# A change to a kernel

A Trainium2 kernel in Tile for eight cores. Each change is traced through the code before it is run; then its result is given, and at the end why.

## The inputs

From the reference program:

~~~python
kernel_name = 'mk_macaron_d1_jaxref_r8_394cdf'
~~~

The reference program's inputs, by name, type and shape, before any split over the cores:

~~~text
L0_attn_x: bfloat16 [8, 512, 256]
L0_attn_Wq: bfloat16 [256, 2048]
L0_attn_bq: bfloat16 [2048]
L0_attn_Wk: bfloat16 [256, 512]
L0_attn_bk: bfloat16 [512]
L0_attn_Wv: bfloat16 [256, 512]
L0_attn_bv: bfloat16 [512]
L0_attn_Wo: bfloat16 [2048, 256]
L0_attn_bo: bfloat16 [256]
L0_ffn_weight: bfloat16 [256, 256]
L0_ffn_bias: bfloat16 [256]
L0_ffn_ln_gamma: bfloat16 [256]
L0_ffn_ln_beta: bfloat16 [256]
~~~

## The kernel

This version passes the check below.

~~~python
import numpy as np
import ml_dtypes
import concourse.bass as bass
from concourse import mybir
from concourse.bass_isa import ReduceOp
from concourse.libnrt import Fabric, PhysicalAddress
from concourse.replica_groups import logical_to_physical_core_id
F32 = mybir.dt.float32
BF16 = mybir.dt.bfloat16
ACT = mybir.ActivationFunctionType
ALU = mybir.AluOpType
AX = mybir.AxisListType
S, E, NQ, NKV, HD = 512, 256, 16, 4, 128
WIN = 64
EPS = 1e-5
ENG = {mybir.EngineType.PE, mybir.EngineType.Activation, mybir.EngineType.DVE}
FT = True
REDO = (mybir.EngineType.PE, mybir.EngineType.Activation, mybir.EngineType.DVE, mybir.EngineType.Pool)
LOW, HIGH = 2.0 ** -49, 2.0 ** 56
GROUPS = [list(range(8))]
def input_shard_spec():
    return {"L0_attn_x": (("core_a", "core_b", "hbm"), None, None)}
def _tables():
    half = HD // 2
    freqs = 1.0 / 10000.0 ** (2.0 * np.arange(half, dtype=np.float64) / HD)
    ang = freqs[:, None] * np.arange(S, dtype=np.float64)[None, :]
    cos, sin = np.cos(ang), np.sin(ang)
    c2 = np.repeat(cos, 2, 0)
    s2 = np.repeat(sin, 2, 0)
    s2[1::2] *= -1.0
    kk = np.arange(128)[:, None]
    r = np.arange(64)[None, :]
    band = ((kk >= r) & (kk <= r + WIN)).astype(np.float64)
    first = band * (kk >= 64)
    masks = np.concatenate([first, band, band, band, band], 1)
    ident = np.eye(128)
    swap = np.zeros((128, 128))
    for p in range(128):
        swap[p ^ 1, p] = 1.0
    addm = np.where(masks[:, :320] > 0, 0.0, -1e30)
    return np.concatenate([c2, s2, masks, ident, swap, addm], 1).astype(ml_dtypes.bfloat16)
T_COS, T_SIN, T_MASK, T_ID, T_SW, T_ADD, T_N = 0, 512, 1024, 1344, 1472, 1600, 1920
def kernel(tc, ins, outs):
    nc = tc.nc
    out = outs[0]
    x_in = ins["L0_attn_x"]
    tabs_d = nc.inline_tensor(_tables(), name="tabs")
    from contextlib import ExitStack
    with ExitStack() as es:
        wp = es.enter_context(tc.sbuf_pool(name="weights", bufs=1))
        ap_ = es.enter_context(tc.sbuf_pool(name="acts", bufs=1))
        rp = es.enter_context(tc.sbuf_pool(name="rot", bufs=3))
        ps = es.enter_context(tc.psum_pool(name="psum", bufs=2))
        x_sb = wp.tile([128, 4, 256], BF16, name="x_sb")
        xr = x_in[0].rearrange("(i p) e -> p i e", p=128)
        fw = wp.tile([128, 2, 256], BF16, name="fw")
        tabs = wp.tile([128, T_N], BF16, name="tabs_sb")
        rows = wp.tile([20, 128], BF16, name="rows")
        gb = wp.tile([4, 128], BF16, name="gb")
        brow = wp.tile([1, 256], BF16, name="brow")
        bo_bc = wp.tile([128, 256], BF16, name="bo_bc")
        bv_bc = wp.tile([128, 512], BF16, name="bv_bc")
        wq = wp.tile([128, 2, 2048], BF16, name="wq")
        wk = wp.tile([128, 2, 512], BF16, name="wk")
        wv = wp.tile([128, 2, 512], BF16, name="wv")
        wo = wp.tile([128, 16, 256], BF16, name="wo")
        nc.sync.dma_start(out=fw[:], in_=ins["L0_ffn_weight"].rearrange("(c p) i -> p c i", p=128))
        nc.scalar.dma_start(out=x_sb[:, 0:2, :], in_=xr[:, 0:2, :])
        nc.sync.dma_start(out=gb[0:2, :], in_=ins["L0_ffn_ln_gamma"].rearrange("(c p) -> c p", p=128))
        nc.sync.dma_start(out=gb[2:4, :], in_=ins["L0_ffn_ln_beta"].rearrange("(c p) -> c p", p=128))
        nc.scalar.preload_act_table_set("natural_log_exp_and_others")
        nc.sync.dma_start(out=brow[:], in_=ins["L0_ffn_bias"].rearrange("(c n) -> c n", c=1))
        nc.sync.dma_start(out=x_sb[:, 2:4, :], in_=xr[:, 2:4, :])
        nc.sync.dma_start(out=wk[:], in_=ins["L0_attn_Wk"].rearrange("(c p) n -> p c n", p=128))
        nc.sync.dma_start(out=rows[0:16, :], in_=ins["L0_attn_bq"].rearrange("(h d) -> h d", d=128))
        nc.sync.dma_start(out=rows[16:20, :], in_=ins["L0_attn_bk"].rearrange("(h d) -> h d", d=128))
        nc.sync.dma_start(out=tabs[:, 0:T_MASK], in_=tabs_d[:, 0:T_MASK])
        wq_r = ins["L0_attn_Wq"].rearrange("(c p) n -> p c n", p=128)
        nc.sync.dma_start(out=wq[:, :, 0:512], in_=wq_r[:, :, 0:512])
        nc.sync.dma_start(out=tabs[:, T_MASK:T_ADD], in_=tabs_d[:, T_MASK:T_ADD])
        nc.sync.dma_start(out=wv[:], in_=ins["L0_attn_Wv"].rearrange("(c p) n -> p c n", p=128))
        for g in range(1, 4):
            nc.sync.dma_start(out=wq[:, :, g * 512:(g + 1) * 512], in_=wq_r[:, :, g * 512:(g + 1) * 512])
        wo_r = ins["L0_attn_Wo"].rearrange("(h p) n -> p h n", p=128)
        for g in range(2):
            nc.sync.dma_start(out=wo[:, g * 8:(g + 1) * 8, :], in_=wo_r[:, g * 8:(g + 1) * 8, :])
        swap = tabs[:, T_SW:T_SW + 128]
        ones = wp.tile([128, 128], BF16, name="ones")
        nc.gpsimd.memset(ones[:], 1.0)
        idt = wp.tile([128, 128], BF16, name="idt")
        nc.gpsimd.affine_select(out=idt[:], in_=ones[:], pattern=[[-1, 128]], compare_op=ALU.is_equal, fill=0.0, base=0, channel_multiplier=1)
        ident = idt[:]
        onesf = wp.tile([128, 128], F32, name="onesf")
        nc.vector.memset(onesf[:], 1.0)
        e1 = wp.tile([128, 3], F32, name="e1")
        nc.vector.memset(e1[:, 2:3], 2.0 ** -63)
        nc.vector.memset(e1[:, 0:1], EPS * EPS)
        nc.vector.memset(e1[:, 1:2], EPS)
        ones32 = wp.tile([128, 32], BF16, name="ones32")
        nc.vector.memset(ones32[:], 1.0)
        half = wp.tile([1, 128], BF16, name="half")
        nc.vector.memset(half[:], 0.5)
        nc.gpsimd.dma_start(out=bv_bc[:], in_=ins["L0_attn_bv"][:].partition_broadcast(128))
        nc.gpsimd.dma_start(out=bo_bc[:], in_=ins["L0_attn_bo"][:].partition_broadcast(128))
        nc.gpsimd.dma_start(out=tabs[:, T_ADD:T_N], in_=tabs_d[:, T_ADD:T_N])
        x1 = ap_.tile([128, 4, 256], F32, name="x1")
        x1b = ap_.tile([128, 4, 256], F32, name="x1b")
        x2 = ap_.tile([128, 4, 256], F32, name="x2")
        x2b = ap_.tile([128, 4, 256], F32, name="x2b")
        x3 = ap_.tile([128, 4, 256], BF16, name="x3")
        recv = [ap_.tile([128, 7, 256], BF16, name=f"recv{t}") for t in range(4)]
        xnT = ap_.tile([128, 2, S], BF16, name="xnT")
        krot = ap_.tile([128, NKV, 64 + S], BF16, name="krot")
        ksw = ap_.tile([128, NKV, 64 + S], BF16, name="ksw")
        nc.gpsimd.memset(krot[:, :, 0:64], 0.0)
        nc.gpsimd.memset(ksw[:, :, 0:64], 0.0)
        v_al = ap_.tile([128, 4, 512], BF16, name="v_al")
        v_sh = ap_.tile([128, 4, 512], BF16, name="v_sh")
        nc.gpsimd.memset(v_sh[0:64, 0, :], 0.0)
        stats = ap_.tile([128, 12, 6], F32, name="stats")
        mv = ap_.tile([128, 12, 2], F32, name="mv")
        rstd = ap_.tile([128, 12, 2], F32, name="rstd")
        t1h = [ap_.tile([128, NKV, 4, 256], BF16, name=f"t1h{h}") for h in range(2)]
        t2h = [ap_.tile([128, NKV, 4, 256], BF16, name=f"t2h{h}") for h in range(2)]
        otf = ap_.tile([128, NQ, 256], BF16, name="otf")
        chk = ap_.tile([128, 24], F32, name="chk")
        good = ap_.tile([128, 24], F32, name="good")
        goodb = ap_.tile([128, 2], BF16, name="goodb")
        flag = ap_.tile([1, 2], mybir.dt.int32, name="flag")
        warm = wp.tile([128, 8], BF16, name="warm")
        nc.gpsimd.partition_broadcast(warm[:], ones32[0:1, 0:8])
        def stat(stage, src, t):
            k = stage * 4 + t
            nc.vector.bn_stats(stats[:, k, :], src[:, t, :])
            nc.vector.bn_aggr(mv[:, k, :], stats[:, k, :])
        def scale(stage, t, double):
            k = stage * 4 + t
            nc.scalar.activation(rstd[:, k, 0:1], mv[:, k, 1:2], ACT.Ln, bias=e1[:, 0:1] if double else e1[:, 1:2], scale=1.0 + EPS if double else 1.0)
            nc.scalar.activation(rstd[:, k, 1:2], rstd[:, k, 0:1], ACT.Exp, scale=-0.5)
        def xhat(stage, src, t):
            k = stage * 4 + t
            xh = rp.tile([128, 256], BF16, name="xh")
            nc.vector.tensor_scalar(out=xh[:], in0=src[:, t, :], scalar1=mv[:, k, 0:1], scalar2=rstd[:, k, 1:2], op0=ALU.subtract, op1=ALU.mult)
            return xh
        def tpose(xh, dst, ptag):
            tp = ps.tile([128, 2, 128], BF16, name="tp", tag=ptag)
            for c in range(2):
                nc.tensor.transpose(tp[:, c, :], xh[:, c * 128:(c + 1) * 128], ident)
            nc.scalar.copy(dst, tp[:])
        def ends(stage, tiles, double):
            k, n = stage * 4 + tiles[0], len(tiles)
            nc.scalar.activation(rstd[:, k:k + n, 0], mv[:, k:k + n, 1], ACT.Ln, bias=e1[:, 0:1] if double else e1[:, 1:2], scale=1.0 + EPS if double else 1.0)
            nc.scalar.activation(rstd[:, k:k + n, 1], rstd[:, k:k + n, 0], ACT.Exp, scale=-0.5)
        xT = ap_.tile([128, 2, S], BF16, name="xT")
        nrm = ap_.tile([128, 4], F32, name="nrm")
        asum = wp.tile([128, 2], F32, name="asum")
        junk = wp.tile([128, 256], BF16, name="junk")
        thr = wp.tile([128, 3], F32, name="thr")
        wraw = wp.tile([128, 2, 256], BF16, name="wraw")
        gbT = wp.tile([128, 4], F32, name="gbT")
        betaB = wp.tile([128, 2, 128], BF16, name="betaB")
        pos = wp.tile([128, 2, 256], BF16, name="pos")
        nwT = wp.tile([128, 2, 256], BF16, name="nwT")
        wT = wp.tile([128, 2, 256], BF16, name="wT")
        cs = wp.tile([128, 256], F32, name="cs")
        fb = wp.tile([128, 256], F32, name="fb")
        bT = wp.tile([128, 20], F32, name="bT")
        G, Bt = {}, {}
        def x_T(t):
            tpose(x_sb[:, t, :], xT[:, :, t * 128:(t + 1) * 128], "o")
        def shift(t):
            nc.vector.tensor_scalar(out=nrm[:, t:t + 1], in0=mv[:, t, 0:1], scalar1=rstd[:, t, 1:2], scalar2=-1.0, op0=ALU.mult, op1=ALU.mult)
        def fb_mm(dst, last=True):
            nc.tensor.matmul(dst, half[:], brow[:], start=last, stop=False)
            for c in range(2):
                nc.tensor.matmul(dst, betaB[:, c, :], nwT[:, c, :], start=False, stop=(c == 1))
        def rest(t):
            G[t] = ps.tile([128, 256], F32, name="g", tag="q")
            nc.tensor.matmul(G[t][:], ident, x_sb[:, t, :], start=True, stop=False)
            fb_mm(G[t][:], last=False)
        def base(t):
            Bt[t] = rp.tile([128, 256], F32, name="Bt")
            nc.vector.scalar_tensor_tensor(out=Bt[t][:], in0=cs[:], scalar=nrm[:, t:t + 1], in1=G[t][:], op0=ALU.mult, op1=ALU.add)
        def main(t):
            f = ps.tile([128, 256], F32, name="f", tag="s")
            for c in range(2):
                nc.tensor.matmul(f[:], xT[:, c, t * 128:(t + 1) * 128], wT[:, c, :], start=(c == 0), stop=(c == 1))
            return f
        def join(t, f):
            nc.vector.scalar_tensor_tensor(out=x1[:, t, :], in0=f[:], scalar=rstd[:, t, 1:2], in1=Bt[t][:], op0=ALU.mult, op1=ALU.add)
        with tc.manual_schedule(engines=ENG):
            nc.vector.tensor_reduce(out=asum[:, 0:1], in_=fw[:, 0, :], axis=AX.X, op=ALU.add, apply_absolute_value=True)
            nc.scalar.activation(junk[:], fw[:, 1, :], ACT.Abs, accum_out=asum[:, 1:2])
            wraw_ps = ps.tile([128, 2, 256], BF16, name="wraw_ps", tag="s")
            for ic in range(2):
                for oc in range(2):
                    nc.tensor.transpose(wraw_ps[:, ic, oc * 128:(oc + 1) * 128], fw[:, oc, ic * 128:(ic + 1) * 128], ident)
            nc.scalar.copy(wraw[:], wraw_ps[:])
            tot = ps.tile([128, 2], F32, name="tot", tag="m", bufs=1)
            nc.tensor.matmul(tot[:], onesf[:], asum[:], start=True, stop=True)
            stat(0, x_sb, 0)
            stat(0, x_sb, 1)
            nc.vector.tensor_reduce(out=thr[:, 2:3], in_=tot[:], axis=AX.X, op=ALU.add)
            nc.vector.tensor_scalar(out=thr[:, 0:1], in0=thr[:, 2:3], scalar1=0.5 / 65536.0, scalar2=0.5 * EPS, op0=ALU.mult, op1=ALU.add)
            nc.vector.tensor_scalar(out=thr[:, 1:2], in0=thr[:, 2:3], scalar1=-0.5 / 65536.0, scalar2=-0.5 * EPS, op0=ALU.mult, op1=ALU.add)
            x_T(0)
            x_T(1)
            ends(0, (0, 1), True)
            nc.vector.tensor_scalar(out=pos[:], in0=wraw[:], scalar1=thr[:, 0:1], scalar2=None, op0=ALU.is_gt)
            nc.vector.scalar_tensor_tensor(out=nwT[:], in0=wraw[:], scalar=thr[:, 1:2], in1=pos[:], op0=ALU.is_lt, op1=ALU.subtract)
            gb_ps = ps.tile([128, 4], BF16, name="gb_ps", tag="m", bufs=1)
            nc.tensor.transpose(gb_ps[:], gb[:], ident[0:4, 0:4])
            nc.scalar.mul(gbT[:], gb_ps[:], -0.5)
            for c in range(2):
                nc.scalar.mul(betaB[:, c, :], onesf[:], gbT[:, 2 + c:3 + c])
            for c in range(2):
                nc.vector.tensor_scalar_mul(wT[:, c, :], nwT[:, c, :], gbT[:, c:c + 1])
            rest(0)
            f0 = main(0)
            cs_ps = ps.tile([128, 256], F32, name="cs_ps", tag="w", bufs=1)
            for c in range(2):
                nc.tensor.matmul(cs_ps[:], ones[:], wT[:, c, :], start=(c == 0), stop=(c == 1))
            nc.scalar.copy(cs[:], cs_ps[:])
            rest(1)
            f1 = main(1)
            shift(0)
            shift(1)
            base(0)
            join(0, f0)
            stat(1, x1, 0)
            scale(1, 0, False)
            base(1)
            join(1, f1)
            xh0 = xhat(1, x1, 0)
            tpose(xh0, xnT[:, :, 0:128], "o")
            stat(1, x1, 1)
            scale(1, 1, False)
            x_T(2)
            x_T(3)
            bT_ps = ps.tile([128, 20], BF16, name="bT_ps", tag="m", bufs=1)
            nc.tensor.transpose(bT_ps[:], rows[:], ident[0:20, 0:20])
            nc.scalar.copy(bT[:], bT_ps[:])
            xh1 = xhat(1, x1, 1)
            tpose(xh1, xnT[:, :, 128:256], "o")
            stat(0, x_sb, 2)
            stat(0, x_sb, 3)
            ends(0, (2, 3), True)
        def fb_make():
            fb_ps = ps.tile([128, 256], F32, name="fb_ps", tag="w", bufs=1)
            fb_mm(fb_ps[:])
            nc.scalar.copy(fb[:], fb_ps[:])
        cos_t = tabs[:, T_COS:T_COS + S]
        sin_t = tabs[:, T_SIN:T_SIN + S]
        wq_v = wq[:].rearrange("p c (h d) -> p c h d", d=HD)
        wk_v = wk[:].rearrange("p c (h d) -> p c h d", d=HD)
        def proj(w, h0, bcol, dst, tsl):
            for hh in range(2):
                qp = ps.tile([128, 2, 256], F32, name="qp", tag="q")
                for j in range(2):
                    for c in range(2):
                        nc.tensor.matmul(qp[:, j, :], w[:, c, h0 + 2 * hh + j], xnT[:, c, tsl], start=(c == 0), stop=(c == 1))
                for j in range(2):
                    k = 2 * hh + j
                    nc.scalar.activation(dst[:, k, :], qp[:, j, :], ACT.Identity, bias=bT[:, bcol + k:bcol + k + 1])
        def k_proj(hf):
            tsl = slice(hf * 256, hf * 256 + 256)
            kr = rp.tile([128, NKV, 256], BF16, name="qa")
            proj(wk_v, 0, 16, kr, tsl)
            u1 = rp.tile([128, NKV, 256], BF16, name="t1")
            u2 = rp.tile([128, NKV, 256], BF16, name="t2")
            for kh in range(2):
                hs = slice(2 * kh, 2 * kh + 2)
                nc.vector.tensor_mul(u1[:, hs], kr[:, hs], cos_t[:, None, tsl].to_broadcast([128, 2, 256]))
                nc.vector.tensor_mul(u2[:, hs], kr[:, hs], sin_t[:, None, tsl].to_broadcast([128, 2, 256]))
            return u1, u2
        def k_rot(hf, u):
            u1, u2 = u
            t0 = hf * 256
            for kh in range(2):
                hs = slice(2 * kh, 2 * kh + 2)
                kp2 = ps.tile([128, 2, 256], F32, name="kp2", tag="q")
                nc.tensor.matmul(kp2[:], ident, u1[:, hs, :], start=True, stop=False)
                nc.tensor.matmul(kp2[:], swap, u2[:, hs, :], start=False, stop=True)
                nc.scalar.copy(krot[:, hs, 64 + t0:64 + t0 + 256], kp2[:])
                for a in range(2):
                    b = 1 - a
                    nc.sync.dma_start(out=ksw[a::2, hs, 64 + t0:64 + t0 + 256], in_=krot[b::2, hs, 64 + t0:64 + t0 + 256])
        def v_proj(t, ptag):
            vp = ps.tile([128, 512], F32, name="vp", tag=ptag)
            for c in range(2):
                nc.tensor.matmul(vp[:], xnT[:, c, t * 128:(t + 1) * 128], wv[:, c, :], start=(c == 0), stop=(c == 1))
            nc.vector.tensor_add(v_al[:, t, :], vp[:], bv_bc[:])
            nc.sync.dma_start(out=v_sh[64:128, t, :], in_=v_al[0:64, t, :])
            if t < 3:
                nc.sync.dma_start(out=v_sh[0:64, t + 1, :], in_=v_al[64:128, t, :])
        T, PP, R, O = {}, {}, {}, {}
        wacc = {}
        def q_proj(s):
            hf, kv = divmod(s, 4)
            tsl = slice(hf * 256, hf * 256 + 256)
            qa = rp.tile([128, 4, 256], BF16, name="qa")
            proj(wq_v, kv * 4, kv * 4, qa, tsl)
            T[s] = qa, t1h[hf][:, kv], t2h[hf][:, kv]
        def q_rot(s, which):
            tsl = slice(s // 4 * 256, s // 4 * 256 + 256)
            tab = sin_t if which else cos_t
            nc.vector.tensor_mul(T[s][1 + which], T[s][0][:], tab[:, None, tsl].to_broadcast([128, 4, 256]))
        def scores(s):
            hf, kv = divmod(s, 4)
            t0 = hf * 256
            _, t1, t2 = T.pop(s)
            P = PP[s] = rp.tile([128, 4, 4, 64], BF16, name="P")
            sps = []
            for bh in range(2):
                sp = ps.tile([128, 2, 256], F32, name="sp", tag="s")
                sps.append(sp)
                for j in range(2):
                    b = 2 * bh + j
                    kb = t0 + b * 64
                    nc.tensor.matmul(sp[:, j, :], krot[:, kv, kb:kb + 128], t1[:, :, b * 64:b * 64 + 64], start=True, stop=False)
                    nc.tensor.matmul(sp[:, j, :], ksw[:, kv, kb:kb + 128], t2[:, :, b * 64:b * 64 + 64], start=False, stop=True)
                nc.scalar.activation(P[:, 2 * bh:2 * bh + 2], sp[:].rearrange("p b (h q) -> p b h q", h=4), ACT.Exp, scale=HD ** -0.5,
                                     accum_out=chk[:, 2 * s + bh:2 * s + bh + 1])
        def mask(s, bh):
            hf, kv = divmod(s, 4)
            Pv = PP[s][:, 2 * bh:2 * bh + 2]
            m0 = T_MASK + 64 * (2 * bh + (1 if hf else 0))
            mk = tabs[:, m0:m0 + 128].rearrange("p (b q) -> p b q", b=2)[:, :, None, :].to_broadcast([128, 2, 4, 64])
            nc.vector.tensor_mul(Pv, Pv, mk)
        def sums(s):
            P = PP[s]
            sm = ps.tile([128, 256], F32, name="sm", tag="m", bufs=1)
            for b in range(4):
                nc.tensor.matmul(sm[32 * b:32 * b + 32, :], ones32[:], P[:, b], start=True, stop=True, tile_position=(0, 32 * b))
            R4 = rp.tile([128, 256], BF16, name="R4")
            lns = rp.tile([128, 256], F32, name="lns")
            nc.scalar.activation(lns[:], sm[:], ACT.Ln, bias=e1[:, 2:3])
            nc.scalar.activation(R4[:], lns[:], ACT.Exp, scale=-1.0, accum_out=chk[:, 16 + s:17 + s])
            Rb = R[s] = rp.tile([128, 4, 256], BF16, name="Rb")
            for b in range(4):
                nc.gpsimd.partition_broadcast(Rb[:, b, :], R4[32 * b:32 * b + 1, :])
        def av(s, bh):
            hf, kv = divmod(s, 4)
            P = PP[s]
            op = ps.tile([128, 2, 256], F32, name="op", tag="o")
            for j in range(2):
                b = 2 * bh + j
                gb_ = hf * 4 + b
                vt = v_al if gb_ % 2 else v_sh
                nc.tensor.matmul(op[:, j, :], vt[:, gb_ // 2, kv * 128:(kv + 1) * 128], P[:, b], start=True, stop=True)
            return op
        def normalize(s, bh, op):
            if bh == 0:
                O[s] = rp.tile([128, 4, 256], BF16, name="OT")
            ov = O[s][:, :, bh * 128:(bh + 1) * 128].rearrange("p h (b q) -> p b h q", b=2)
            nc.vector.tensor_mul(ov, op[:].rearrange("p b (h q) -> p b h q", h=4), R[s][:, 2 * bh:2 * bh + 2, :].rearrange("p b (h q) -> p b h q", h=4))
        def outp(s):
            hf, kv = divmod(s, 4)
            OT = O.pop(s)
            if kv == 0:
                wacc[hf] = ps.tile([128, 2, 256], F32, name="wacc", tag="w", bufs=1)
            w = wacc[hf]
            for j in range(2):
                for h in range(4):
                    nc.tensor.matmul(w[:, j, :], OT[:, h, j * 128:(j + 1) * 128], wo[:, kv * 4 + h, :],
                                     start=(kv == 0 and h == 0 and j == 0), stop=(kv == 3 and h == 3), skip_group_check=True)
        x2T = ap_.tile([128, 2, S], BF16, name="x2T")
        def end_a(hf, w=None):
            w = wacc[hf] if w is None else w
            for j in range(2):
                t = 2 * hf + j
                nc.vector.tensor_add(x2[:, t, :], w[:, j, :], x1b[:, t, :])
                stat(2, x2, t)
                scale(2, t, True)
        def end_b(hf):
            for j in range(2):
                t = 2 * hf + j
                tpose(xhat(2, x2, t), x2T[:, :, t * 128:(t + 1) * 128], "q")
                nc.vector.tensor_add(x2b[:, t, :], x2[:, t, :], fb[:])
        def end_c(hf):
            for j in range(2):
                t = 2 * hf + j
                f = ps.tile([128, 256], F32, name="f", tag="q")
                for c in range(2):
                    nc.tensor.matmul(f[:], x2T[:, c, t * 128:(t + 1) * 128], wT[:, c, :], start=(c == 0), stop=(c == 1))
                nc.vector.tensor_add(x3[:, t, :], f[:], x2b[:, t, :])
        def judge(hf):
            nc.vector.tensor_scalar(out=good[:, 12 * hf:12 * hf + 8], in0=chk[:, 8 * hf:8 * hf + 8], scalar1=HIGH, scalar2=None, op0=ALU.is_le)
            nc.vector.tensor_scalar(out=good[:, 12 * hf + 8:12 * hf + 12], in0=chk[:, 16 + 4 * hf:20 + 4 * hf], scalar1=1.0 / LOW, scalar2=None, op0=ALU.is_le)
            nc.vector.tensor_reduce(out=goodb[:, hf:hf + 1], in_=good[:, 12 * hf:12 * hf + 12], axis=AX.X, op=ALU.min)
        def verdict(hf):
            cnt = ps.tile([1, 1], F32, name="cnt", tag="m", bufs=1)
            nc.tensor.matmul(cnt[:], ones32[:, 0:1], goodb[:, hf:hf + 1], start=True, stop=True)
            nc.vector.tensor_copy(flag[0:1, hf:hf + 1], cnt[:])
        def repair(hf, ops=None):
            fl = nc.values_load(flag[0:1, hf:hf + 1], engines=REDO)
            with tc.If(fl < 128, preferred_fallthrough_block=FT):
                redo(hf, ops)
        def redo(hf, ops):
            t0 = hf * 256
            for kv in range(NKV):
                sf = rp.tile([128, 4, 4, 64], F32, name="sf", bufs=1)
                for bh in range(2):
                    sp = ps.tile([128, 2, 256], F32, name="spf", tag="s")
                    for j in range(2):
                        b = 2 * bh + j
                        kb = t0 + b * 64
                        nc.tensor.matmul(sp[:, j, :], krot[:, kv, kb:kb + 128], t1h[hf][:, kv, :, b * 64:b * 64 + 64], start=True, stop=False)
                        nc.tensor.matmul(sp[:, j, :], ksw[:, kv, kb:kb + 128], t2h[hf][:, kv, :, b * 64:b * 64 + 64], start=False, stop=True)
                    a0 = T_ADD + 64 * (2 * bh + (1 if hf else 0))
                    am = tabs[:, a0:a0 + 128].rearrange("p (b q) -> p b q", b=2)[:, :, None, :].to_broadcast([128, 2, 4, 64])
                    nc.vector.tensor_add(sf[:, 2 * bh:2 * bh + 2], sp[:].rearrange("p b (h q) -> p b h q", h=4), am)
                sf2 = sf[:].rearrange("p b h q -> p (b h q)")
                red = rp.tile([128, 1024], F32, name="red", bufs=1)
                nc.gpsimd.partition_all_reduce(red[:], sf2, 128, ReduceOp.max)
                nc.vector.tensor_tensor(out=sf2, in0=sf2, in1=red[:], op=ALU.subtract)
                nc.scalar.activation(sf2, sf2, ACT.Exp, scale=HD ** -0.5)
                nc.gpsimd.partition_all_reduce(red[:], sf2, 128, ReduceOp.add)
                nc.vector.reciprocal(red[:], red[:])
                pf = rp.tile([128, 4, 256], BF16, name="pf", bufs=1)
                nc.vector.tensor_mul(pf[:].rearrange("p b x -> p (b x)"), sf2, red[:])
                for bh in range(2):
                    last = hf == 1 and kv == 3
                    op = ops[bh] if last else ps.tile([128, 2, 256], F32, name="opf", tag="q")
                    for j in range(2):
                        b = 2 * bh + j
                        gb_ = hf * 4 + b
                        vt = v_al if gb_ % 2 else v_sh
                        nc.tensor.matmul(op[:, j, :], vt[:, gb_ // 2, kv * 128:(kv + 1) * 128], pf[:, b], start=True, stop=True)
                    if not last:
                        ov = otf[:, 4 * kv:4 * kv + 4, bh * 128:(bh + 1) * 128].rearrange("p h (b q) -> p b h q", b=2)
                        nc.scalar.copy(ov, op[:].rearrange("p b (h q) -> p b h q", h=4))
            if hf == 1:
                nc.vector.memset(R[7][:], 1.0)
            w = wacc[hf]
            nh = 12 if hf else 16
            for j in range(2):
                for h in range(nh):
                    nc.tensor.matmul(w[:, j, :], otf[:, h, j * 128:(j + 1) * 128], wo[:, h, :], start=(h == 0 and j == 0), stop=(hf == 0 and h == nh - 1), skip_group_check=True)
        def send(cc, t):
            for arm in tc.SwitchCoreId([mybir.EngineType.Pool], n=128):
                r = arm.logical % 8
                if r == 0:
                    if t == 0:
                        cc.wait_entry_barrier(synchronizes=[])
                    cc.wait_inc(cc.sems[t], 3 * 16 + 4 * 8, acquire=[recv[t][:]])
                    continue
                tgt = PhysicalAddress.from_phys(logical_to_physical_core_id(arm.logical - r))
                pa = arm.pa
                mask_ = Fabric.Trn2.get_dma_mask(pa.rid, int(pa.se_id), tgt.rid, int(tgt.se_id))
                cc.remote_dma(recv[t][:, r - 1, :], x3[:, t, :], remote_sem=cc.sems[t],
                              pid=tgt.pnc, routing_id=tgt.rid, dma_engine_mask=mask_)
        def store(pid, tiles):
            with tc.If(pid == 0):
                for t in tiles:
                    nc.sync.dma_start(out=out[0, t * 128:(t + 1) * 128, :], in_=x3[:, t, :])
                for t in tiles:
                    nc.sync.dma_start(out=out[1:8, t * 128:(t + 1) * 128, :].rearrange("r p e -> p r e"), in_=recv[t][:])
        u = k_proj(0)
        q_proj(0)
        k_rot(0, u)
        q_rot(0, 0)
        q_rot(0, 1)
        v_proj(0, "o")
        v_proj(1, "o")
        q_proj(1)
        for t in (0, 1):
            nc.vector.tensor_add(x1b[:, t, :], x1[:, t, :], bo_bc[:])
        q_rot(1, 0)
        q_rot(1, 1)
        fb_make()
        for t in (2, 3):
            rest(t)
            f = main(t)
            shift(t)
            base(t)
            join(t, f)
        for t in (2, 3):
            stat(1, x1, t)
            scale(1, t, False)
        hold, fl = {}, {}
        with tc.collective(replica_groups=GROUPS, shared_outs=[r[:] for r in recv], sems=4) as cc:
            for s in range(8):
                scores(s)
                if s >= 1:
                    ops = [av(s - 1, 0), av(s - 1, 1)]
                if s == 0:
                    for t in (2, 3):
                        tpose(xhat(1, x1, t), xnT[:, :, t * 128:(t + 1) * 128], "o")
                if s < 6:
                    q_proj(s + 2)
                for bh in range(2):
                    mask(s, bh)
                    if s >= 1:
                        normalize(s - 1, bh, ops[bh])
                if s == 0:
                    hold["u"] = k_proj(1)
                if s == 1:
                    k_rot(1, hold["u"])
                    for t in (2, 3):
                        v_proj(t, "o")
                if s == 5:
                    end_b(0)
                sums(s)
                if s < 6:
                    q_rot(s + 2, 0)
                    q_rot(s + 2, 1)
                if s == 2:
                    for t in (2, 3):
                        nc.vector.tensor_add(x1b[:, t, :], x1[:, t, :], bo_bc[:])
                if s == 5:
                    end_c(0)
                if s >= 1:
                    outp(s - 1)
                if s == 4:
                    judge(0)
                    verdict(0)
                    repair(0)
                    end_a(0)
            judge(1)
            ops = [av(7, 0), av(7, 1)]
            verdict(1)
            repair(1, ops)
            send(cc, 0)
            send(cc, 1)
            normalize(7, 0, ops[0])
            normalize(7, 1, ops[1])
            outp(7)
            end_a(1)
            end_b(1)
            end_c(1)
            send(cc, 2)
            send(cc, 3)
        pid = nc.sync.partition_id()
        store(pid, [0, 1])
        store(pid, [2, 3])
~~~

## The check

Each version is built for the chip and then run in the instruction-level simulator with its race detector on. The run must end, and the outputs must be finite and agree with the reference within bounds. A version can fail by a data race, a semaphore race, a deadlock, NaN or inf, wrong values, a read of memory that it has not written, or a refusal by the build. The simulator fills memory that was never written with NaN and refuses most reads of bytes that still belong to an earlier tile. Tile gives a tile its slot at its first write; tiles of one tag take their slots in the order in which the code first writes them, while other ready work may be reordered; a deadlock over slots is found when the kernel is built.

## Change 1, to the kernel above

~~~diff
--- before.py
+++ after.py
@@ -90,6 +90,8 @@
         idt = wp.tile([128, 128], BF16, name="idt")
         nc.gpsimd.affine_select(out=idt[:], in_=ones[:], pattern=[[-1, 128]], compare_op=ALU.is_equal, fill=0.0, base=0, channel_multiplier=1)
         ident = idt[:]
+        heat = wp.tile([128, 512], BF16, name="heat")
+        nc.vector.memset(heat[:], 0.0)
         onesf = wp.tile([128, 128], F32, name="onesf")
         nc.vector.memset(onesf[:], 1.0)
         e1 = wp.tile([128, 3], F32, name="e1")
@@ -188,67 +190,6 @@
             return f
         def join(t, f):
             nc.vector.scalar_tensor_tensor(out=x1[:, t, :], in0=f[:], scalar=rstd[:, t, 1:2], in1=Bt[t][:], op0=ALU.mult, op1=ALU.add)
-        with tc.manual_schedule(engines=ENG):
-            nc.vector.tensor_reduce(out=asum[:, 0:1], in_=fw[:, 0, :], axis=AX.X, op=ALU.add, apply_absolute_value=True)
-            nc.scalar.activation(junk[:], fw[:, 1, :], ACT.Abs, accum_out=asum[:, 1:2])
-            wraw_ps = ps.tile([128, 2, 256], BF16, name="wraw_ps", tag="s")
-            for ic in range(2):
-                for oc in range(2):
-                    nc.tensor.transpose(wraw_ps[:, ic, oc * 128:(oc + 1) * 128], fw[:, oc, ic * 128:(ic + 1) * 128], ident)
-            nc.scalar.copy(wraw[:], wraw_ps[:])
-            tot = ps.tile([128, 2], F32, name="tot", tag="m", bufs=1)
-            nc.tensor.matmul(tot[:], onesf[:], asum[:], start=True, stop=True)
-            stat(0, x_sb, 0)
-            stat(0, x_sb, 1)
-            nc.vector.tensor_reduce(out=thr[:, 2:3], in_=tot[:], axis=AX.X, op=ALU.add)
-            nc.vector.tensor_scalar(out=thr[:, 0:1], in0=thr[:, 2:3], scalar1=0.5 / 65536.0, scalar2=0.5 * EPS, op0=ALU.mult, op1=ALU.add)
-            nc.vector.tensor_scalar(out=thr[:, 1:2], in0=thr[:, 2:3], scalar1=-0.5 / 65536.0, scalar2=-0.5 * EPS, op0=ALU.mult, op1=ALU.add)
-            x_T(0)
-            x_T(1)
-            ends(0, (0, 1), True)
-            nc.vector.tensor_scalar(out=pos[:], in0=wraw[:], scalar1=thr[:, 0:1], scalar2=None, op0=ALU.is_gt)
-            nc.vector.scalar_tensor_tensor(out=nwT[:], in0=wraw[:], scalar=thr[:, 1:2], in1=pos[:], op0=ALU.is_lt, op1=ALU.subtract)
-            gb_ps = ps.tile([128, 4], BF16, name="gb_ps", tag="m", bufs=1)
-            nc.tensor.transpose(gb_ps[:], gb[:], ident[0:4, 0:4])
-            nc.scalar.mul(gbT[:], gb_ps[:], -0.5)
-            for c in range(2):
-                nc.scalar.mul(betaB[:, c, :], onesf[:], gbT[:, 2 + c:3 + c])
-            for c in range(2):
-                nc.vector.tensor_scalar_mul(wT[:, c, :], nwT[:, c, :], gbT[:, c:c + 1])
-            rest(0)
-            f0 = main(0)
-            cs_ps = ps.tile([128, 256], F32, name="cs_ps", tag="w", bufs=1)
-            for c in range(2):
-                nc.tensor.matmul(cs_ps[:], ones[:], wT[:, c, :], start=(c == 0), stop=(c == 1))
-            nc.scalar.copy(cs[:], cs_ps[:])
-            rest(1)
-            f1 = main(1)
-            shift(0)
-            shift(1)
-            base(0)
-            join(0, f0)
-            stat(1, x1, 0)
-            scale(1, 0, False)
-            base(1)
-            join(1, f1)
-            xh0 = xhat(1, x1, 0)
-            tpose(xh0, xnT[:, :, 0:128], "o")
-            stat(1, x1, 1)
-            scale(1, 1, False)
-            x_T(2)
-            x_T(3)
-            bT_ps = ps.tile([128, 20], BF16, name="bT_ps", tag="m", bufs=1)
-            nc.tensor.transpose(bT_ps[:], rows[:], ident[0:20, 0:20])
-            nc.scalar.copy(bT[:], bT_ps[:])
-            xh1 = xhat(1, x1, 1)
-            tpose(xh1, xnT[:, :, 128:256], "o")
-            stat(0, x_sb, 2)
-            stat(0, x_sb, 3)
-            ends(0, (2, 3), True)
-        def fb_make():
-            fb_ps = ps.tile([128, 256], F32, name="fb_ps", tag="w", bufs=1)
-            fb_mm(fb_ps[:])
-            nc.scalar.copy(fb[:], fb_ps[:])
         cos_t = tabs[:, T_COS:T_COS + S]
         sin_t = tabs[:, T_SIN:T_SIN + S]
         wq_v = wq[:].rearrange("p c (h d) -> p c h d", d=HD)
@@ -456,19 +397,91 @@
                     nc.sync.dma_start(out=out[0, t * 128:(t + 1) * 128, :], in_=x3[:, t, :])
                 for t in tiles:
                     nc.sync.dma_start(out=out[1:8, t * 128:(t + 1) * 128, :].rearrange("r p e -> p r e"), in_=recv[t][:])
-        u = k_proj(0)
-        q_proj(0)
-        k_rot(0, u)
-        q_rot(0, 0)
-        q_rot(0, 1)
-        v_proj(0, "o")
-        v_proj(1, "o")
+        def heat_pe(n, cols, tag="w"):
+            hp = ps.tile([128, 512], F32, name="hp", tag=tag, bufs=1)
+            for _ in range(n):
+                nc.tensor.matmul(hp[:, 0:cols], heat[:, 0:128], heat[:, 0:cols], start=True, stop=True)
+        with tc.manual_schedule(engines=ENG):
+            heat_pe(5, 512)
+            nc.vector.tensor_reduce(out=asum[:, 0:1], in_=fw[:, 0, :], axis=AX.X, op=ALU.add, apply_absolute_value=True)
+            nc.scalar.activation(junk[:], fw[:, 1, :], ACT.Abs, accum_out=asum[:, 1:2])
+            wraw_ps = ps.tile([128, 2, 256], BF16, name="wraw_ps", tag="s")
+            for ic in range(2):
+                for oc in range(2):
+                    nc.tensor.transpose(wraw_ps[:, ic, oc * 128:(oc + 1) * 128], fw[:, oc, ic * 128:(ic + 1) * 128], ident)
+            nc.scalar.copy(wraw[:], wraw_ps[:])
+            tot = ps.tile([128, 2], F32, name="tot", tag="m", bufs=1)
+            nc.tensor.matmul(tot[:], onesf[:], asum[:], start=True, stop=True)
+            stat(0, x_sb, 0)
+            stat(0, x_sb, 1)
+            nc.vector.tensor_reduce(out=thr[:, 2:3], in_=tot[:], axis=AX.X, op=ALU.add)
+            nc.vector.tensor_scalar(out=thr[:, 0:1], in0=thr[:, 2:3], scalar1=0.5 / 65536.0, scalar2=0.5 * EPS, op0=ALU.mult, op1=ALU.add)
+            nc.vector.tensor_scalar(out=thr[:, 1:2], in0=thr[:, 2:3], scalar1=-0.5 / 65536.0, scalar2=-0.5 * EPS, op0=ALU.mult, op1=ALU.add)
+            x_T(0)
+            x_T(1)
+            ends(0, (0, 1), True)
+            nc.vector.tensor_scalar(out=pos[:], in0=wraw[:], scalar1=thr[:, 0:1], scalar2=None, op0=ALU.is_gt)
+            nc.vector.scalar_tensor_tensor(out=nwT[:], in0=wraw[:], scalar=thr[:, 1:2], in1=pos[:], op0=ALU.is_lt, op1=ALU.subtract)
+            gb_ps = ps.tile([128, 4], BF16, name="gb_ps", tag="m", bufs=1)
+            nc.tensor.transpose(gb_ps[:], gb[:], ident[0:4, 0:4])
+            nc.scalar.mul(gbT[:], gb_ps[:], -0.5)
+            for c in range(2):
+                nc.scalar.mul(betaB[:, c, :], onesf[:], gbT[:, 2 + c:3 + c])
+            for c in range(2):
+                nc.vector.tensor_scalar_mul(wT[:, c, :], nwT[:, c, :], gbT[:, c:c + 1])
+            shift(0)
+            shift(1)
+            for t in range(2):
+                G[t] = ps.tile([128, 256], F32, name="g", tag="q")
+                nc.tensor.matmul(G[t][:], ident, x_sb[:, t, :], start=True, stop=False)
+                nc.tensor.matmul(G[t][:], half[:], brow[:], start=False, stop=False)
+            heat_pe(4, 128)
+            for c in range(2):
+                nc.tensor.matmul(G[0][:], betaB[:, c, :], nwT[:, c, :], start=False, stop=(c == 1))
+            cs_ps = ps.tile([128, 256], F32, name="cs_ps", tag="w", bufs=1)
+            for c in range(2):
+                nc.tensor.matmul(cs_ps[:], ones[:], wT[:, c, :], start=(c == 0), stop=(c == 1))
+            nc.scalar.copy(cs[:], cs_ps[:])
+            f0 = main(0)
+            for c in range(2):
+                nc.tensor.matmul(G[1][:], betaB[:, c, :], nwT[:, c, :], start=False, stop=(c == 1))
+            f1 = main(1)
+            fb_ps = ps.tile([128, 256], F32, name="fb_ps", tag="w", bufs=1)
+            fb_mm(fb_ps[:])
+            base(0)
+            join(0, f0)
+            base(1)
+            stat(1, x1, 0)
+            scale(1, 0, False)
+            join(1, f1)
+            xh0 = xhat(1, x1, 0)
+            stat(1, x1, 1)
+            scale(1, 1, False)
+            heat_pe(4, 256, "m")
+            tpose(xh0, xnT[:, :, 0:128], "o")
+            xh1 = xhat(1, x1, 1)
+            tpose(xh1, xnT[:, :, 128:256], "o")
+            bT_ps = ps.tile([128, 20], BF16, name="bT_ps", tag="m", bufs=1)
+            nc.tensor.transpose(bT_ps[:], rows[:], ident[0:20, 0:20])
+            nc.scalar.copy(bT[:], bT_ps[:])
+            nc.scalar.copy(fb[:], fb_ps[:])
+            stat(0, x_sb, 2)
+            stat(0, x_sb, 3)
+            u = k_proj(0)
+            x_T(2)
+            x_T(3)
+            q_proj(0)
+            k_rot(0, u)
+            ends(0, (2, 3), True)
+            q_rot(0, 0)
+            q_rot(0, 1)
+            v_proj(0, "o")
+            v_proj(1, "o")
         q_proj(1)
         for t in (0, 1):
             nc.vector.tensor_add(x1b[:, t, :], x1[:, t, :], bo_bc[:])
         q_rot(1, 0)
         q_rot(1, 1)
-        fb_make()
         for t in (2, 3):
             rest(t)
             f = main(t)
~~~

### Trace

1. The hunks in order.
- Hunk 1 adds `heat`, `[128, 512]` BF16 (1024 bytes per partition, pool `wp`), and a DVE `memset` of it to 0.0.
- Hunk 2 removes the manual block and `fb_make` from their early place.
- Hunk 3 adds `heat_pe` (PSUM `hp`, `[128, 512]` F32, tag "w" or "m", `bufs=1`). It re-creates the block after `store` with three heat calls, splits `rest(0)` and `rest(1)` into pieces, moves `fb_ps` (tag "w") inside, and moves `k_proj(0)`, `q_proj(0)`, `k_rot(0, u)`, two `q_rot` and two `v_proj` inside. `x_T(2)`, `x_T(3)` and `ends(0, (2, 3), True)` come later. The call of `fb_make()` goes.

2. Are all names bound when the block runs? It calls `k_proj`, `q_proj`, `k_rot`, `q_rot`, `v_proj` and the dict `T`; all now stand above it. `cos_t`, `sin_t`, `wq_v` and `wk_v` are set before. `heat_pe` is defined directly above. `u` is bound inside a `with`, which opens no Python scope. `fb_make` has no caller left. Names close.

3. Heat operands. `nc.tensor.matmul(hp[:, 0:cols], heat[:, 0:128], heat[:, 0:cols], ...)` has K=128, M=128 and N of 512, 128 or 256. The output is at most 512 fp32, which is 2 KiB. The Trainium skill (PSUM page) allows one matmul output of up to one bank, so 512 fits exactly. Both operands are BF16 in SBUF, and `nc.vector.memset(heat[:], 0.0)` writes all 512 columns before the first read. Each heat matmul has `start=True`, so nothing old is added, and no instruction reads `hp`. Zero products cannot make NaN.

4. PSUM banks: q 2, s 2, o 2, m 1, w 1, in total 8. `hp` says `bufs=1` for "w" and "m", as the other tiles of those tags do. No new tag appears, so the space is still 8 banks.

5. Tag "w" by hand: hp(5), hp(4), `cs_ps`, `fb_ps`, then `wacc` at `outp(0)`. hp(4) follows hp(5), both written by PE only. `cs_ps` follows hp(4), also on PE. `fb_ps` needs the ACT read `nc.scalar.copy(cs[:], cs_ps[:])`. Does that copy depend on anything behind `fb_mm` on PE? It needs the two `cs_ps` matmuls, which stand before `fb_mm`, and the earlier ACT work: Abs, the wraw copy, two x_T copies, Ln/Exp, gbT, betaB. None of that needs a later PE instruction. `wacc` needs the copy into `fb`, inside the block. No cycle.

6. Tag "m": `tot`, `gb_ps`, hp(4, 256), `bT_ps`, then `sm` at `sums(0)`. `tot` is freed by the DVE reduce into `thr`, before DVE needs `gbT`. `gb_ps` is freed by `nc.scalar.mul(gbT[:], ...)`, which comes long before the third heat on PE. `bT_ps` then follows PE's own writes, and its reader is the next ACT copy but for the two xnT copies. These need xh0 and xh1 from DVE, which need `scale(1, 0)` and `scale(1, 1)`, issued on ACT before the copies. Closed.

7. Tag "s": `wraw_ps`, f0, f1. f1 takes the slot of `wraw_ps`, freed by the early ACT copy. Next are f for t=2 and t=3 outside, needing `join(0)` and `join(1)`, both in the block.

8. Tag "q": G[0], G[1], two qp of `k_proj`, two of `q_proj(0)`, two kp2. The first qp needs G[0] released by `base(0)`, the second G[1] by `base(1)`. On DVE, `base(0)` needs cs, nrm and G[0] complete; `base(1)` needs G[1] complete. The G matmuls finish on PE before `f1`, ahead of `k_proj`. The DVE order base(0), join(0), base(1), stat, join(1) waits on f0 and f1, also earlier on PE. qp of `q_proj(0)` needs ACT's bias copies of `k_proj`, which come earlier on ACT. kp2 needs u1 and u2 from DVE; DVE reaches them after stat(0, x_sb, 2) and (3), which wait only for a load. No loop.

9. Tag "o": x_T(0), x_T(1), xh0, xh1, x_T(2), x_T(3), vp0, vp1. Each of the first six is freed by an ACT copy that keeps the same relative order, with no PE instruction ahead of its own producer. For x_T(2), ACT meets its copy after the `k_proj` activations, and PE likewise issues it after the `k_proj` matmuls. vp0 waits for the x_T(2) copy, which lies before `q_proj(0)` on ACT. The DVE add frees vp; it stands after `q_rot(0, 1)`, whose `qa` comes from earlier ACT work.

10. Accumulation groups. G[0] and G[1] are now open together: `start=True` by ident, then half, then a heat in another bank, then the beta pair. The skill's PSUM page says a first matmul clears bits over its own 2 KiB bank. G[0] and G[1] hold two separate slots of "q", the heat is in "w", and f0 is in "s". No clear reaches another open group. Is the sum the old one? x + half·b + two beta terms, with stop at c=1: the same four terms as `rest`. `fb_mm(fb_ps[:])` starts with `start=last`=True and gives the old fb.

11. First reads of the moved data. `shift(0)` reads mv and `rstd[:, 0, 1:2]`, written by `stat` and `ends(0, (0, 1), True)` above it. `proj` reads `bT`, copied from `bT_ps` before `k_proj(0)`. It reads `xnT` columns 0 to 255, written by tpose of xh0 and xh1 just before. For t=2 and 3 outside, `main` reads xT from x_T(2) and x_T(3), and `shift` reads rstd from `ends(0, (2, 3), True)`, whose mv comes from the two stats above. `fb` is first read in `end_b(0)` at s=5. All are written first.

12. Loads inside an in-order block: PE reaches `v_proj` only when wv is in, and DVE needs `bv_bc`. Can the sync queue block this? `k_rot` issues ksw loads on sync that wait for krot. Even if one were queued before wv, krot depends on wk, rows, tabs, wq[0:512] and xnT, none of them on wv. For data, the v_sh copies wait on `v_al` alone. The block lists only PE, ACT and DVE; how the builder places sync DMAs inside it is not printed, but Tile tracks their data dependences on krot and v_al.

13. Rotating SBUF: "qa" is taken by kr, qa0, qa1, then s=0, the former order. Three buffers cover kr, qa0 and qa1, and kr is freed by the u1 and u2 multiplies. "t1" and "t2" first serve u1 and u2 once here. "xh" serves xh0 and xh1; "Bt" serves t=0 and 1. Space grows by 1 KiB. Sizes are roughly 30 KiB of weights, 8 KiB of other `wp`, 97 KiB of acts, 45 KiB rotating ×3 and 10 KiB single, about 190 KiB against the skill's 208 usable. The margin exceeds 5 KiB.

14. Weighing. No fault was followed to a failure. The riskiest new access is `fb_ps` taking the single "w" bank after two unread heat tiles and `cs_ps`; `nc.scalar.copy(cs[:], cs_ps[:])`, which depends on no later PE instruction, closes it. Next are the waits of `k_proj` for G's slots, closed by `base(0)` and `base(1)`. The forecast is a pass; the remaining doubt is the builder's handling of DMAs inside the manual block.

Verdict before the run: it passes the check (chance of passing: 89 in 100).

### Result

The version passed the check.

## Why change 1 passed

A near version deadlocked:

~~~text
concourse.bass_interp.DeadlockException: Deadlock detected!
Tile hp_293 (needed by I-294, InstMatmult from kernel.py::403) is waiting for a slot of tag 'w' of pool 'psum' (bufs=1); all of that tag's slots are held by fb_ps_273.
If the tiles on a line above must be live at the same time, raise bufs= for their tag or give some of them another tag.
Core 0, ins I-295, InstMatmult from kernel.py::403 deadlocked waiting for instruction I-294, InstMatmult from kernel.py::403 to start in instruction I-295
Core 0, ins I-296, InstMatmult from kernel.py::403 deadlocked waiting for instruction I-295, InstMatmult from kernel.py::403 to start in instruction I-296
[cut]
~~~

From that version to this one:

~~~diff
--- before.py
+++ after.py
@@ -398,6 +398,6 @@
                 for t in tiles:
                     nc.sync.dma_start(out=out[1:8, t * 128:(t + 1) * 128, :].rearrange("r p e -> p r e"), in_=recv[t][:])
-        def heat_pe(n, cols):
-            hp = ps.tile([128, 512], F32, name="hp", tag="w", bufs=1)
+        def heat_pe(n, cols, tag="w"):
+            hp = ps.tile([128, 512], F32, name="hp", tag=tag, bufs=1)
             for _ in range(n):
                 nc.tensor.matmul(hp[:, 0:cols], heat[:, 0:128], heat[:, 0:cols], start=True, stop=True)
@@ -458,5 +458,5 @@
             stat(1, x1, 1)
             scale(1, 1, False)
-            heat_pe(4, 256)
+            heat_pe(4, 256, "m")
             tpose(xh0, xnT[:, :, 0:128], "o")
             xh1 = xhat(1, x1, 1)
~~~

The place most likely to break is the third heat call inside the manual block, which issues PE, ACT and DVE work in code order. At that point `fb_ps` holds the one bank of tag "w". Its only reader, `nc.scalar.copy(fb[:], fb_ps[:])`, stands further down, after both `tpose` calls and the copy into `bT`.

In the near version that call was `heat_pe(4, 256)`, so `hp` wanted tag "w". The message says so: `hp_293` waits for tag 'w', "all of that tag's slots are held by fb_ps_273". The heat would wait for the copy into `fb`. On ACT that copy follows the copies inside `tpose(xh0, ...)` and `tpose(xh1, ...)`, whose PE transposes stand behind the heat: a cycle. The `[cut]` hides the rest of the chain, so those links come from the code.

Here `heat_pe(4, 256, "m")` takes tag "m". Its previous tile, `gb_ps`, is released by `nc.scalar.mul(gbT[:], gb_ps[:], -0.5)`, which needs no later PE instruction. The next "m" tile, `bT_ps`, waits only for PE's own heat writes. On "w", `wacc` comes after the block, when `fb` is copied.

The deciding rule, slot order against engine order, comes from the code and the message.

On a chip. No chip run of this version is shown, and a pass in the simulator leaves that open.

The trace in hindsight. Step 6 decided it: it lists hp(4, 256) between `gb_ps` and `bT_ps` and names the `gbT` copy as the release; step 5 rightly leaves that heat out of "w". Step 14 ranks `fb_ps` taking the bank as the riskiest access; the closer risk was a heat asking for "w" while `fb_ps` is live.

Step 7 holds: `k_rot` and `q_proj` use "q", so the next "s" tiles after f1 are f for t=2 and t=3, and their slots come free through `join(0, f0)` and `join(1, f1)`, both of which step 7 names.

Step 13's total is a rough sum, and parts of it are off: the other `wp` tiles with `heat` come to about 9.5 KiB, not 8, the acts to about 96 KiB, not 97, and the rotating tiles are 15 KiB three times, which makes 45. The total of about 190 KiB still holds, and the build's acceptance settles the space. Step 12 rested on unprinted builder behaviour for sync DMAs; the pass settles that for the build and simulator.

To carry over. When a scratch PSUM tile is added to a single-slot tag inside a block with fixed engine order, find the last reader of the tile then holding the slot, and check that no work ahead of that reader on its engine depends on instructions behind the new write.
